# Embedding lookups, pairwise feature dot products and a three-layer scoring network

A Trainium2 kernel in raw Bass, and a series of changes to it. Each change is traced through the code, then its result is given.

The kernel scores 2048 samples in eight blocks of two 128-sample tiles, with raw semaphores ordering five engine queues. Rows of 22 features are fetched by indirect DMA into `gathered` and transposed on the tensor engine, while ten features are looked up by matmuls of `high` and `low` table halves against one-hots kept in a three-slot ring, `onehot`. The scalar engine copies both kinds of result out of PSUM into `embT`, from which the tensor engine takes each sample's pairwise dot products into `dots`. The vector and scalar engines move those into `pairs`, and three dense layers turn `pairs` into one score per sample. The layers of block `k - 1` are interleaved with the lookups and transposes of block `k`, and counts such as `onehot_ready`, `lookups`, `turned` and `rows_ready` grow by a fixed number per block.

## The inputs

The reference program's inputs, by name, type and shape:

~~~text
dense_ctx: float32 [2048, 16]
ids: int32 [2048, 32]
tbl_0: float32 [1250, 128]
tbl_1: float32 [12500, 128]
tbl_2: float32 [12500, 128]
tbl_3: float32 [1000, 128]
tbl_4: float32 [1000, 128]
tbl_5: float32 [1000, 128]
tbl_6: float32 [125000, 128]
tbl_7: float32 [1000, 128]
tbl_8: float32 [1250, 128]
tbl_9: float32 [12500, 128]
tbl_10: float32 [12500, 128]
tbl_11: float32 [1250, 128]
tbl_12: float32 [12500, 128]
tbl_13: float32 [1000, 128]
tbl_14: float32 [1250, 128]
tbl_15: float32 [1250, 128]
tbl_16: float32 [1250, 128]
tbl_17: float32 [12500, 128]
tbl_18: float32 [12500, 128]
tbl_19: float32 [1000, 128]
tbl_20: float32 [1000, 128]
tbl_21: float32 [1000, 128]
tbl_22: float32 [1250, 128]
tbl_23: float32 [12500, 128]
tbl_24: float32 [1250, 128]
tbl_25: float32 [1250, 128]
tbl_26: float32 [1250, 128]
tbl_27: float32 [1250, 128]
tbl_28: float32 [1250, 128]
tbl_29: float32 [1000, 128]
tbl_30: float32 [1250, 128]
tbl_31: float32 [1250, 128]
W_top1: float32 [512, 512]
b_top1: float32 [512]
W_top2: float32 [512, 256]
b_top2: float32 [256]
W_top3: float32 [256, 1]
~~~

## The kernel

This version passes the check below.

~~~python
from contextlib import ExitStack
import concourse.bass as bass
from concourse import mybir
F32 = mybir.dt.float32
F16 = mybir.dt.float16
F32R = mybir.dt.float32r
I32 = mybir.dt.int32
ALU = mybir.AluOpType
ACT = mybir.ActivationFunctionType
P = 128
BATCH = 2048
FEATS = 32
DENSE = 16
TILES = BATCH // P
BLOCK_TILES = 2
BLOCKS = TILES // BLOCK_TILES
BS = BLOCK_TILES * P
LAST = BLOCKS - 1
FIRST_TILE = slice(0, P)
SECOND_TILE = slice(P, BS)
GROUP = 4
LOOKED = (3, 4, 5, 7, 13, 19, 20, 21, 29, 0)
CHUNKS = (8,) * 9 + (10,)
RP = 125
MAX_CHUNKS = max(CHUNKS)
GATHERED = tuple(f for f in range(FEATS) if f not in LOOKED)
ORDER = GATHERED + LOOKED
NG = len(GATHERED)
NL = len(LOOKED)
RING = 3
RAW = 3
FIRST_TURNS = 4
GROUPS = -(-NG // GROUP)
CHUNK_AT = [sum(CHUNKS[:j]) for j in range(NL + 1)]
SLOT_CHUNKS = [max(CHUNKS[j::RING]) for j in range(RING)]
SLOT_AT = [sum(SLOT_CHUNKS[:j]) for j in range(RING + 1)]
ALIKE = [(j, j + CHUNKS.count(CHUNKS[j])) for j in range(NL) if j == 0 or CHUNKS[j] != CHUNKS[j - 1]]
LOOKED_BANKS = -(-NL // 2)
QUADS = 4
QT = P // QUADS
PLANES = 6
WHOLE = ((0, 32, 26, 6, 0),
         (1, 32, 20, 6, 0),
         (2, 32, 0, 6, 0),
         (3, 32, 6, 2, 0))
ON_TOP = ((0, 1, 1, 1, 5),
          (1, 8, 2, 6, 0),
          (2, 20, 14, 6, 0),
          (3, 14, 8, 6, 0))
DENSE_AT = (3, 16, 2)
H1 = 512
H2 = 256
C1 = H1 // P
C2 = H2 // P
SECOND_TURNS = C1 - (GROUPS - FIRST_TURNS)
assert SECOND_TURNS + 4 == GROUPS
DMA = 16
def group(g):
    return range(g * GROUP, min((g + 1) * GROUP, NG))
def turns_after_lookup(j):
    return [j // 2] if j % 2 == 1 and j // 2 < FIRST_TURNS else []
def turns_after_chunk(c):
    return ((0, FIRST_TURNS + c),) if FIRST_TURNS + c < GROUPS else ((1, FIRST_TURNS + c - GROUPS),)
def build(nc, ids, lookup_ids, lookup_counts, row_counts, first_rows, tables, dense, eye, w1, b1, w2, b2, w3, out):
    with ExitStack() as ctx:
        def sb(name, shape, dt=F32):
            return ctx.enter_context(nc.sbuf_tensor(name, shape, dt))
        def pb(name, shape):
            return ctx.enter_context(nc.psum_tensor(name, shape, F32))
        def sem(name):
            return ctx.enter_context(nc.semaphore(name))
        ids_sb = sb("ids_sb", [P, TILES, FEATS], I32)
        counts_sb = sb("counts_sb", [P, 2, FEATS])
        rows_all = sb("rows_all", [P, TILES, FEATS], I32)
        rows = [sb(f"rows{h}", [P, FEATS], I32) for h in range(2)]
        gathered = sb("gathered", [P, 2, NG, P])
        lookup_counts_sb = sb("lookup_counts_sb", [BLOCKS * NL, 2])
        lookup_row = sb("lookup_row", [BLOCKS * NL, BS], F16)
        lookup_rows = nc.dram_tensor("lookup_rows", (BLOCKS, NL * BS), F16).ap()
        row_sb = sb("row_sb", [P, NL, BS], F16)
        first_rows_sb = sb("first_rows_sb", [P, len(ALIKE)])
        onehot = sb("onehot", [P, SLOT_AT[RING], BS], F32R)
        high = sb("high", [P, CHUNK_AT[NL] * P], F32R)
        low = sb("low", [P, CHUNK_AT[NL] * P], F32R)
        embT = sb("embT", [P, BS, FEATS])
        pairs = sb("pairs", [P, PLANES, BS])
        lookup_sb = pairs[0:BLOCKS * NL, 0, :].bitcast(I32)
        lookup_wrapped = pairs[0:BLOCKS * NL, 1, :]
        wrapped = pairs[:, 2:4, :].rearrange("p r b -> p (r b)").rearrange("p (t f) -> p t f", f=FEATS)
        eye_sb = sb("eye_sb", [P, P])
        w1_place = sb("w1_place", [P, RAW * MAX_CHUNKS * P])
        w1_sb = w1_place[:, 0:PLANES * H1].rearrange("p (r n) -> p r n", r=PLANES)
        raw = w1_place[0:RP].rearrange("p (s n) -> p s n", s=RAW)
        w2_sb = sb("w2_sb", [P, C1, H2])
        w3_sb = sb("w3_sb", [P, C2])
        b1_sb = sb("b1_sb", [P, C1])
        b2_sb = sb("b2_sb", [P, C2])
        h1T = sb("h1T", [P, C1, BS])
        h2T = sb("h2T", [P, C2, BS])
        y_sb = sb("y_sb", [P, TILES])
        dots = pb("dots", [P, QT, FEATS])
        trans = [pb(f"trans{k}", [P, GROUP, P]) for k in range(2)]
        hidden = [pb(f"hidden{k}", [P, H1]) for k in range(2)]
        looked = [pb(f"looked{k}", [P, 2, BS]) for k in range(2)]
        y_ps = hidden[0][:, BS:BS + BLOCK_TILES]
        ids_loaded = sem("ids_loaded")
        lookup_ids_loaded = sem("lookup_ids_loaded")
        index_step = sem("index_step")
        rows_ready = sem("rows_ready")
        lookup_step = sem("lookup_step")
        lookup_stored = sem("lookup_stored")
        row_loaded = sem("row_loaded")
        rows_shifted = sem("rows_shifted")
        first_rows_loaded = sem("first_rows_loaded")
        raw_loaded = [sem(f"raw_loaded{k}") for k in range(RAW)]
        high_done = sem("high_done")
        low_done = sem("low_done")
        onehot_ready = sem("onehot_ready")
        lookups = sem("lookups")
        looked_free = sem("looked_free")
        admitted = sem("admitted")
        eye_loaded = sem("eye_loaded")
        dense_in = sem("dense_in")
        weights_loaded = sem("weights_loaded")
        got = [[sem(f"got{h}_{q}") for q in range(GROUPS)] for h in range(2)]
        turned = sem("turned")
        trans_free = sem("trans_free")
        dotted = sem("dotted")
        whole_dve = sem("whole_dve")
        whole_act = sem("whole_act")
        pairs_dve = sem("pairs_dve")
        pairs_act = sem("pairs_act")
        layer_out = sem("layer_out")
        relu_done = sem("relu_done")
        y_out = sem("y_out")
        y_moved = sem("y_moved")
        stored = sem("stored")
        def move_dots(copy, h, quads, parts):
            for s in quads:
                for c, n, m, cols, r in parts:
                    inst = copy(
                        pairs[32 * c:32 * c + n, r:r + cols, h * P + s * QT:h * P + (s + 1) * QT].rearrange(
                            "p r t -> p t r"),
                        dots[32 * s:32 * s + n, :, m:m + cols])
            return inst
        block = ctx.enter_context(nc.Block())
        @block.sync
        def _(sp):
            sp.dma_start(ids_sb[:], ids.rearrange("(p t) f -> p t f", t=TILES)).then_inc(ids_loaded, DMA)
            sp.dma_start(lookup_sb, lookup_ids).then_inc(lookup_ids_loaded, DMA)
            for j, f in enumerate(LOOKED):
                if j >= RAW:
                    sp.wait_ge(low_done, j - RAW + 1)
                src = tables[f].rearrange("(p c) d -> p (c d)", c=CHUNKS[j])
                for p0, p1 in ((0, RP // 16 * 16), (RP // 16 * 16, RP)):
                    sp.dma_start(raw[p0:p1, j % RAW, 0:CHUNKS[j] * P], src[p0:p1, :]).then_inc(raw_loaded[j % RAW], DMA)
            sp.wait_ge(low_done, NL)
            for dst, src in ((w1_sb, w1), (w2_sb[:], w2), (w3_sb[:], w3), (b1_sb[:], b1), (b2_sb[:], b2)):
                sp.dma_start(dst, src).then_inc(weights_loaded, DMA)
            def load_dense(k):
                sp.wait_ge(dotted, 2 * k + 1)
                c, n, r = DENSE_AT
                sp.dma_start(pairs[32 * c + n:32 * c + n + DENSE, r:r + 1, :], dense[bass.ds(k, 1), :, :].rearrange(
                    "o f b -> f o b")).then_inc(dense_in, DMA)
            with sp.Fori(0, LAST) as k:
                sp.wait_ge(onehot_ready, NL * (k + 1))
                sp.dma_start(row_sb[:], lookup_rows[bass.ds(k + 1, 1), :].broadcast_to([P, NL * BS]).rearrange(
                    "p (j b) -> p j b", j=NL)).then_inc(row_loaded, DMA)
                load_dense(k)
            load_dense(LAST)
            sp.wait_ge(y_moved, BLOCKS + 1)
            sp.dma_start(out.rearrange("(p t) o -> p (t o)", t=TILES), y_sb[:]).then_inc(stored, DMA)
            sp.wait_ge(stored, DMA)
        @block.gpsimd
        def _(pool):
            def one_block(k, first):
                for h in range(BLOCK_TILES):
                    pool.wait_ge(rows_ready, 2 * k + (h + 1))
                    pool.sem_inc(admitted)
                    for q in range(GROUPS):
                        if not first:
                            pool.wait_ge(turned, 2 * GROUPS * (k - 1) + (GROUPS * h + q + 1))
                            pool.sem_inc(admitted)
                        for g in group(q):
                            f = GATHERED[g]
                            nc.gpsimd.indirect_dma_start(
                                out=gathered[:, h, g, :], out_offset=None, in_=tables[f],
                                in_offset=bass.IndirectOffsetOnAxis(ap=rows[h][:, f:f + 1], axis=0),
                            ).then_inc(got[h][q], DMA)
            one_block(0, True)
            with pool.Fori(1, BLOCKS) as k:
                one_block(k, False)
        @block.vector
        def _(dve):
            dve.sem_inc(y_moved)
            step = 0
            def tile_rows(step, t0, t1):
                nrows, last = (counts_sb[:, n:n + 1, :].broadcast_to([P, t1 - t0, FEATS]) for n in range(2))
                nc.vector.scalar_tensor_tensor(wrapped[:, t0:t1], ids_sb[:, t0:t1], 0.0, nrows, ALU.is_lt,
                                               ALU.mult).then_inc(index_step, 1)
                dve.wait_ge(index_step, step + 1)
                nc.vector.tensor_tensor(wrapped[:, t0:t1], wrapped[:, t0:t1], ids_sb[:, t0:t1],
                                        ALU.add).then_inc(index_step, 1)
                dve.wait_ge(index_step, step + 2)
                nc.vector.scalar_tensor_tensor(rows_all[:, t0:t1], wrapped[:, t0:t1], 0.0, last, ALU.max,
                                               ALU.min).then_inc(index_step, 1)
                dve.wait_ge(index_step, step + 3)
            dve.wait_ge(ids_loaded, 2 * DMA)
            tile_rows(0, 0, 2)
            for h in range(2):
                nc.vector.tensor_copy(rows[h][:], rows_all[:, h, :]).then_inc(rows_ready, 1)
            dve.wait_ge(lookup_ids_loaded, 2 * DMA)
            nc.vector.tensor_scalar(lookup_wrapped, lookup_sb, 0.0, lookup_counts_sb[:, 0:1], ALU.is_lt,
                                    ALU.mult).then_inc(lookup_step, 1)
            dve.wait_ge(lookup_step, 1)
            nc.vector.tensor_tensor(lookup_wrapped, lookup_wrapped, lookup_sb, ALU.add).then_inc(lookup_step, 1)
            dve.wait_ge(lookup_step, 2)
            nc.vector.tensor_scalar(lookup_row[:], lookup_wrapped, 0.0, lookup_counts_sb[:, 1:2], ALU.max,
                                    ALU.min).then_inc(lookup_step, 1)
            tile_rows(3, 2, TILES)
            dve.wait_ge(lookup_step, 3)
            nc.vector.memset(pairs[96:P, 2:PLANES, :], 0.0).then_inc(pairs_dve, 1)
            def split_low(j):
                dve.wait_ge(high_done, j + 1)
                part = slice(CHUNK_AT[j] * P, CHUNK_AT[j + 1] * P)
                nc.vector.tensor_tensor(low[0:RP, part], raw[:, j % RAW, 0:CHUNKS[j] * P],
                                        high[0:RP, part].bitcast(F32), ALU.subtract).then_inc(low_done, 1)
            def make_onehot(j):
                for c in range(CHUNKS[j]):
                    inst = nc.vector.tensor_scalar(onehot[0:RP, SLOT_AT[j % RING] + c, :], row_sb[0:RP, j, :],
                                                   float(c), None, ALU.is_equal)
                inst.then_inc(onehot_ready, 1)
            def next_rows(k, h):
                for q in range(GROUPS):
                    dve.wait_ge(got[h][q], len(group(q)) * DMA * (k + 1))
                nc.vector.tensor_copy(rows[h][:], rows_all[:, bass.ds(2 * k + (2 + h), 1), :].rearrange(
                    "p o f -> p (o f)")).then_inc(rows_ready, 1)
            def other_onehots(k):
                for j in range(RING + 1, NL):
                    dve.wait_ge(lookups, NL * k + (j - RING + 1))
                    make_onehot(j)
            def first_onehots(k, after_lookups=True):
                dve.wait_ge(row_loaded, DMA * (k + 1))
                for n, (j0, j1) in enumerate(ALIKE):
                    inst = nc.vector.tensor_scalar(row_sb[:, j0:j1, :], row_sb[:, j0:j1, :],
                                                   first_rows_sb[:, n:n + 1], None, ALU.subtract)
                inst.then_inc(rows_shifted, 1)
                dve.wait_ge(rows_shifted, k + 1)
                if after_lookups:
                    dve.wait_ge(lookups, NL * k)
                for j in range(RING):
                    make_onehot(j)
            def next_onehot(k):
                dve.wait_ge(lookups, NL * k + 1)
                make_onehot(RING)
            def move_dots_of(k, h):
                dve.wait_ge(dotted, 2 * k + (h + 1))
                move_dots(nc.vector.tensor_copy, h, (0, 1), WHOLE).then_inc(whole_dve, 1)
                dve.wait_ge(whole_dve, 2 * k + (h + 1))
                move_dots(nc.vector.tensor_copy, h, (0, 1), ON_TOP).then_inc(pairs_dve, 1)
            def move_results(k):
                dve.wait_ge(y_out, k + 1)
                nc.vector.tensor_copy(y_sb[:, bass.ds(2 * k, 2)], y_ps).then_inc(y_moved, 1)
            for j in range(RING):
                split_low(j)
            dve.wait_ge(first_rows_loaded, DMA)
            first_onehots(0, False)
            for j in range(RING, NL):
                split_low(j)
                dve.wait_ge(lookups, j - RING + 1)
                make_onehot(j)
            next_rows(0, 0)
            first_onehots(1)
            move_dots_of(0, 0)
            move_dots_of(0, 1)
            next_rows(0, 1)
            next_onehot(1)
            with dve.Fori(1, LAST) as k:
                other_onehots(k)
                next_rows(k, 0)
                first_onehots(k + 1)
                move_dots_of(k, 0)
                move_results(k - 1)
                next_onehot(k + 1)
                move_dots_of(k, 1)
                next_rows(k, 1)
            other_onehots(LAST)
            move_dots_of(LAST, 0)
            move_results(LAST - 1)
            move_dots_of(LAST, 1)
            move_results(LAST)
        @block.scalar
        def _(act):
            act.dma_start(counts_sb[:], row_counts).then_inc(ids_loaded, DMA)
            act.dma_start(lookup_counts_sb[:], lookup_counts).then_inc(lookup_ids_loaded, DMA)
            act.dma_start(first_rows_sb[:], first_rows).then_inc(first_rows_loaded, DMA)
            act.dma_start(eye_sb[:], eye).then_inc(eye_loaded, DMA)
            act.sem_inc(pairs_act)
            act.sem_inc(trans_free, 2)
            act.sem_inc(looked_free, 2)
            def round_high(j):
                act.wait_ge(raw_loaded[j % RAW], 2 * DMA * (j // RAW + 1))
                nc.scalar.copy(high[0:RP, CHUNK_AT[j] * P:CHUNK_AT[j + 1] * P],
                               raw[:, j % RAW, 0:CHUNKS[j] * P]).then_inc(high_done, 1)
            round_high(0)
            act.wait_ge(lookup_step, 3)
            act.dma_start(lookup_rows.rearrange("k (j b) -> (k j) b", j=NL), lookup_row[:]).then_inc(lookup_stored, DMA)
            round_high(1)
            round_high(2)
            act.wait_ge(lookup_stored, DMA)
            act.dma_start(row_sb[:], lookup_rows[0:1, :].broadcast_to([P, NL * BS]).rearrange(
                "p (j b) -> p j b", j=NL)).then_inc(row_loaded, DMA)
            round_high(3)
            def move_turned(k, h, g):
                act.wait_ge(turned, 2 * GROUPS * k + (GROUPS * h + g + 1))
                places = group(g)
                nc.scalar.copy(
                    embT[:, h * P:(h + 1) * P, places[0]:places[-1] + 1].rearrange("p b f -> p f b"),
                    trans[g % 2][:, 0:len(places), :]).then_inc(trans_free, 1)
            def lookups_and_turns(k, with_highs=False):
                for j in range(NL):
                    if with_highs and j + RING + 1 < NL:
                        round_high(j + RING + 1)
                    if j % 2 == 1 or j == NL - 1:
                        first = j // 2 * 2
                        act.wait_ge(lookups, NL * k + (j + 1))
                        nc.scalar.copy(embT[:, :, NG + first:NG + j + 1].rearrange("p b f -> p f b"),
                                       looked[j // 2 % 2][:, 0:j + 1 - first, :]).then_inc(looked_free, 1)
                    for g in turns_after_lookup(j):
                        move_turned(k, 0, g)
            def relu(rnd, u, cols=slice(0, BS)):
                c, (dst, bias) = (u, (h1T, b1_sb)) if u < C1 else (u - C1, (h2T, b2_sb))
                act.wait_ge(layer_out, (C1 + C2) * rnd + (u + 1))
                nc.scalar.activation(dst[:, c, cols], hidden[u % 2][:, cols], ACT.Relu,
                                     bias=bias[:, c:c + 1]).then_inc(relu_done, 1)
            def move_dots_of(k, h):
                act.wait_ge(dotted, 2 * k + (h + 1))
                move_dots(nc.scalar.copy, h, (2, 3), WHOLE).then_inc(whole_act, 1)
                act.wait_ge(whole_act, 2 * k + (h + 1))
                move_dots(nc.scalar.copy, h, (2, 3), ON_TOP).then_inc(pairs_act, 1)
            def layers_and_turns(k):
                for c in range(C1):
                    relu(k - 1, c)
                    for h, g in turns_after_chunk(c):
                        move_turned(k, h, g)
                move_dots_of(k, 0)
                move_turned(k, 1, SECOND_TURNS)
                relu(k - 1, C1)
                move_turned(k, 1, SECOND_TURNS + 1)
                relu(k - 1, C1 + 1)
                move_turned(k, 1, SECOND_TURNS + 2)
            lookups_and_turns(0, True)
            for g in range(FIRST_TURNS, GROUPS):
                move_turned(0, 0, g)
            move_dots_of(0, 0)
            for g in range(GROUPS):
                move_turned(0, 1, g)
            move_dots_of(0, 1)
            act.wait_ge(weights_loaded, 5 * DMA)
            with act.Fori(1, LAST) as k:
                lookups_and_turns(k)
                layers_and_turns(k)
                move_turned(k, 1, GROUPS - 1)
                move_dots_of(k, 1)
            lookups_and_turns(LAST)
            layers_and_turns(LAST)
            for c in range(C1):
                relu(LAST, c, FIRST_TILE)
                if c == C1 - 2:
                    move_turned(LAST, 1, GROUPS - 1)
            move_dots_of(LAST, 1)
            for c in range(C2):
                relu(LAST, C1 + c, FIRST_TILE)
            for u in range(C1 + C2):
                relu(BLOCKS, u, SECOND_TILE)
        @block.tensor
        def _(pe):
            pe.wait_ge(eye_loaded, DMA)
            def look_up(k, j):
                bank, half = j // 2 % 2, j % 2
                if half == 0:
                    pe.wait_ge(looked_free, LOOKED_BANKS * k + (j // 2 + 1 + (LOOKED_BANKS % 2 if j == 0 else 0)))
                pe.wait_ge(onehot_ready, NL * k + (j + 1))
                for c in range(CHUNKS[j]):
                    at = (CHUNK_AT[j] + c) * P
                    for part in (high, low):
                        inst = nc.tensor.matmul(looked[bank][:, half, :], part[0:RP, at:at + P],
                                                onehot[0:RP, SLOT_AT[j % RING] + c, :],
                                                start=(c == 0 and part is high),
                                                stop=(c == CHUNKS[j] - 1 and part is low))
                inst.then_inc(lookups, 1)
            def turn(k, h, g):
                pe.wait_ge(got[h][g], len(group(g)) * DMA * (k + 1))
                pe.wait_ge(trans_free, 2 * GROUPS * k + (GROUPS * h + g + 1))
                for j, place in enumerate(group(g)):
                    inst = nc.tensor.transpose(trans[g % 2][:, j, :], gathered[:, h, place, :], eye_sb[:])
                inst.then_inc(turned, 1)
            def dot(k, h):
                pe.wait_ge(looked_free, LOOKED_BANKS * k + (LOOKED_BANKS + 2))
                pe.wait_ge(trans_free, 2 * GROUPS * k + (GROUPS * (h + 1) + 2))
                pe.wait_ge(pairs_dve, 2 * k + (h + 1))
                pe.wait_ge(pairs_act, 2 * k + (h + 1))
                for t in range(QT):
                    for s in range(QUADS):
                        e = embT[:, h * P + s * QT + t, :]
                        inst = nc.tensor.matmul(dots[32 * s:32 * s + 32, t, :], e, e, start=True, stop=True)
                inst.then_inc(dotted, 1)
            def layer1(rnd, c, cols=slice(0, BS)):
                if c >= 2:
                    pe.wait_ge(relu_done, (C1 + C2) * rnd + (c - 1))
                for r in range(PLANES):
                    inst = nc.tensor.matmul(hidden[c % 2][:, cols], w1_sb[:, r, c * P:(c + 1) * P],
                                            pairs[:, r, cols], start=(r == 0), stop=(r == PLANES - 1))
                inst.then_inc(layer_out, 1)
            def layer2(rnd, c, cols=slice(0, BS)):
                pe.wait_ge(relu_done, (C1 + C2) * rnd + C1)
                for r in range(C1):
                    inst = nc.tensor.matmul(hidden[c % 2][:, cols], w2_sb[:, r, c * P:(c + 1) * P],
                                            h1T[:, r, cols], start=(r == 0), stop=(r == C1 - 1))
                inst.then_inc(layer_out, 1)
            def layer3(rnd):
                pe.wait_ge(relu_done, (C1 + C2) * (rnd + 1))
                for h in range(BLOCK_TILES):
                    for r in range(C2):
                        inst = nc.tensor.matmul(y_ps[:, h:h + 1], h2T[:, r, h * P:(h + 1) * P], w3_sb[:, r:r + 1],
                                                start=(r == 0), stop=(r == C2 - 1))
                inst.then_inc(y_out, 1)
            def wait_pairs(tiles, blocks):
                pe.wait_ge(pairs_dve, tiles + 1)
                pe.wait_ge(pairs_act, tiles + 1)
                pe.wait_ge(dense_in, DMA * blocks)
            for j in range(NL):
                pe.wait_ge(low_done, j + 1)
                look_up(0, j)
                for g in turns_after_lookup(j):
                    turn(0, 0, g)
            for g in range(FIRST_TURNS, GROUPS):
                turn(0, 0, g)
            dot(0, 0)
            for g in range(GROUPS):
                turn(0, 1, g)
            dot(0, 1)
            look_up(1, 0)
            pe.wait_ge(weights_loaded, 5 * DMA)
            def block_before(k):
                for j in range(1, NL):
                    look_up(k, j)
                    for g in turns_after_lookup(j):
                        turn(k, 0, g)
                wait_pairs(2 * k, k)
                pe.wait_ge(y_moved, k)
                for c in range(C1):
                    layer1(k - 1, c)
                    for h, g in turns_after_chunk(c):
                        turn(k, h, g)
                dot(k, 0)
                turn(k, 1, SECOND_TURNS)
                layer2(k - 1, 0)
                turn(k, 1, SECOND_TURNS + 1)
                layer2(k - 1, 1)
                turn(k, 1, SECOND_TURNS + 2)
            with pe.Fori(1, LAST) as k:
                block_before(k)
                turn(k, 1, GROUPS - 1)
                look_up(k + 1, 0)
                layer3(k - 1)
                dot(k, 1)
            block_before(LAST)
            layer3(LAST - 1)
            wait_pairs(TILES - 1, BLOCKS)
            pe.wait_ge(y_moved, BLOCKS)
            for c in range(C1):
                layer1(LAST, c, FIRST_TILE)
                if c == C1 - 2:
                    turn(LAST, 1, GROUPS - 1)
            dot(LAST, 1)
            for c in range(C2):
                layer2(LAST, c, FIRST_TILE)
            wait_pairs(TILES, BLOCKS)
            pe.wait_ge(relu_done, (C1 + C2) * BLOCKS)
            for c in range(C1):
                layer1(BLOCKS, c, SECOND_TILE)
            for c in range(C2):
                layer2(BLOCKS, c, SECOND_TILE)
            layer3(BLOCKS)
def pair_rows():
    import numpy as np
    lies = {}
    for c, n, m, cols, r in WHOLE + ON_TOP:
        for row in range(n):
            for col in range(cols):
                lies[32 * c + row, r + col] = (row, m + col)
    where = {f: n for n, f in enumerate(ORDER)}
    first = {}
    for at, pair in lies.items():
        first.setdefault(frozenset(pair), at)
    place = np.full((P, PLANES), -1)
    at = 0
    for a in range(FEATS):
        for b in range(a + 1, FEATS):
            place[first[frozenset((where[a], where[b]))]] = at
            at += 1
    c, n, r = DENSE_AT
    place[32 * c + n:32 * c + n + DENSE, r] = at + np.arange(DENSE)
    return place
def kernel(**inputs):
    import concourse.bacc as bacc
    import numpy as np
    from concourse.bass_utils import run_bass_kernel_spmd
    tables = [np.ascontiguousarray(inputs[f"tbl_{f}"]) for f in range(FEATS)]
    w_top1 = np.asarray(inputs["W_top1"])
    counts = np.array([t.shape[0] for t in tables], np.float32)
    arrays = {
        "ids": np.ascontiguousarray(inputs["ids"]),
        "lookup_ids": np.ascontiguousarray(
            np.asarray(inputs["ids"])[:, LOOKED].reshape(P, BLOCKS, BLOCK_TILES, NL).transpose(1, 3, 2, 0)
        ).reshape(BLOCKS * NL, BS),
        "lookup_counts": np.tile(np.stack([counts, counts - 1], 1)[list(LOOKED)], (BLOCKS, 1)),
        "first_rows": np.arange(P, dtype=np.float32)[:, None] * np.array([CHUNKS[j] for j, _ in ALIKE], np.float32),
        "row_counts": np.ascontiguousarray(np.broadcast_to(np.stack([counts, counts - 1]), (P, 2, FEATS))),
        "dense": np.ascontiguousarray(
            np.asarray(inputs["dense_ctx"]).reshape(P, BLOCKS, BLOCK_TILES, DENSE).transpose(1, 3, 2, 0)
        ).reshape(BLOCKS, DENSE, BS),
        "eye": np.eye(P, dtype=np.float32),
        "w1": np.ascontiguousarray(np.pad(w_top1, ((0, 1), (0, 0)))[pair_rows()]),
        "b1": np.ascontiguousarray(np.asarray(inputs["b_top1"]).reshape(C1, P).T),
        "w2": np.ascontiguousarray(np.asarray(inputs["W_top2"]).reshape(C1, P, H2).transpose(1, 0, 2)),
        "b2": np.ascontiguousarray(np.asarray(inputs["b_top2"]).reshape(C2, P).T),
        "w3": np.ascontiguousarray(np.asarray(inputs["W_top3"]).reshape(C2, P).T),
    }
    for f, table in enumerate(tables):
        arrays[f"tbl_{f}"] = table
    nc = bacc.Bacc("TRN2", target_bir_lowering=False, num_devices=1)
    ap = {n: nc.dram_tensor(n, a.shape, mybir.dt.from_np(a.dtype), kind="ExternalInput").ap()
          for n, a in arrays.items()}
    out = nc.dram_tensor("y", (BATCH, 1), F32, kind="ExternalOutput").ap()
    build(nc, ap["ids"], ap["lookup_ids"], ap["lookup_counts"], ap["row_counts"], ap["first_rows"],
          [ap[f"tbl_{f}"] for f in range(FEATS)], ap["dense"], ap["eye"],
          ap["w1"], ap["b1"], ap["w2"], ap["b2"], ap["w3"], out)
    return run_bass_kernel_spmd(nc, [arrays], core_ids=[0]).results[0]["y"]
~~~

## The check

Each version is built for the chip and then run in the instruction-level simulator with its race detector on. The run must end, and the outputs must be finite and agree with the reference within bounds. A version can fail by a data race (a PSUM bank conflict among them), a semaphore race, a deadlock, NaN or inf, wrong values, a read of memory that it has not written, or a refusal by the build. The simulator fills memory that was never written with NaN and refuses most reads of bytes that still belong to an earlier tile.

## Change 1, to the kernel above

~~~diff
--- before.py
+++ after.py
@@ -236,7 +236,7 @@
                 nc.vector.tensor_copy(rows[h][:], rows_all[:, bass.ds(2 * k + (2 + h), 1), :].rearrange(
                     "p o f -> p (o f)")).then_inc(rows_ready, 1)
             def other_onehots(k):
-                for j in range(RING + 1, NL):
+                for j in range(RING, NL):
                     dve.wait_ge(lookups, NL * k + (j - RING + 1))
                     make_onehot(j)
             def first_onehots(k, after_lookups=True):
@@ -250,9 +250,6 @@
                     dve.wait_ge(lookups, NL * k)
                 for j in range(RING):
                     make_onehot(j)
-            def next_onehot(k):
-                dve.wait_ge(lookups, NL * k + 1)
-                make_onehot(RING)
             def move_dots_of(k, h):
                 dve.wait_ge(dotted, 2 * k + (h + 1))
                 move_dots(nc.vector.tensor_copy, h, (0, 1), WHOLE).then_inc(whole_dve, 1)
@@ -274,14 +271,12 @@
             move_dots_of(0, 0)
             move_dots_of(0, 1)
             next_rows(0, 1)
-            next_onehot(1)
             with dve.Fori(1, LAST) as k:
                 other_onehots(k)
                 next_rows(k, 0)
                 first_onehots(k + 1)
                 move_dots_of(k, 0)
                 move_results(k - 1)
-                next_onehot(k + 1)
                 move_dots_of(k, 1)
                 next_rows(k, 1)
             other_onehots(LAST)
~~~

The change drops `next_onehot`, and `other_onehots` now starts at `RING`, so the vector engine makes that one-hot at the start of a block's own pass. Two things are to be checked: whether the `onehot_ready` increments still arrive in the order and number that `look_up` counts, and whether the tensor engine can finish `look_up(k, 0)` before `make_onehot(RING)` of that block is issued.

Ahead of its loop the vector engine makes ten one-hots for block 0, and `first_onehots(1)` adds three, so `onehot_ready` stands at 13. Iteration `k` adds seven from `other_onehots(k)` and three from `first_onehots(k + 1)`; `other_onehots(LAST)` adds the last seven. That is 80, ten per block in order of `j`, so `NL * k + (j + 1)` belongs to table `j` of block `k`, as `look_up` counts it.

`make_onehot(RING)` rewrites slot 0 after `lookups` reaches 10k + 1, the end of `look_up(k, 0)`. That lookup needs `onehot_ready` at 10k + 1, supplied by `first_onehots(k)`, and `looked_free` at 5k + 2, the initial 2 plus five copies for each earlier block. Apart from `whole_dve`, which the vector engine raises itself, the vector steps in between wait for `dot(k - 1, 1)`, for tensor work before it, or for gathers of block k - 1. The tensor queue holds that dot and `look_up(k, 0)` ahead of `look_up(k, 3)`, the first user of the moved one-hot, so every wait can be met.

Verdict: it passes the check.

Result: the version passed the check.

## Change 2, to the kernel above

~~~diff
--- before.py
+++ after.py
@@ -231,8 +231,7 @@
                                                    float(c), None, ALU.is_equal)
                 inst.then_inc(onehot_ready, 1)
             def next_rows(k, h):
-                for q in range(GROUPS):
-                    dve.wait_ge(got[h][q], len(group(q)) * DMA * (k + 1))
+                dve.wait_ge(turned, 2 * GROUPS * k + GROUPS * (h + 1))
                 nc.vector.tensor_copy(rows[h][:], rows_all[:, bass.ds(2 * k + (2 + h), 1), :].rearrange(
                     "p o f -> p (o f)")).then_inc(rows_ready, 1)
             def other_onehots(k):
~~~

The change makes `next_rows` wait on one count of `turned` in place of the counts of `got[h][q]` for every group. Two things are to be checked: whether that count implies that every gather reading `rows[h]` for the block has completed, and whether the tensor engine can reach that count without anything the vector engine does only after the wait.

`turned` rises once per `turn`, on its last transpose, and the Trainium skill's TensorE page states that matmuls complete in program order. The tensor queue runs `turn(k, 0, 0)` to `turn(k, 0, 5)` and then the six of the second tile, so 12k + 6(h + 1) marks the end of `turn(k, h, 5)`. Each of the six turns first waits for `got[h][g]` at `len(group(g)) * DMA * (k + 1)`, so all 22 gathers reading `rows[h]` have completed.

For `h` = 0 in the loop, `turn(k, 0, 5)` stands behind lookups needing `onehot_ready` up to 10k + 10, from `other_onehots(k)`. It also stands behind `pairs_dve` at 2k + 1, from `move_dots_of(k - 1, 1)`, and `y_moved` at k; all three come earlier on the vector queue. Its `trans_free` of 12k + 6 needs the four moves in `lookups_and_turns(k)`. In block 0 the lookups ahead of it have finished one-hots, and the turns ahead of it wait for gathers and scalar copies. For `h` = 1, `move_dots_of(k, 1)` has already waited for `dot(k, 1)`, issued after `turn(k, 1, 5)`.

Verdict: it passes the check.

Result: the version passed the check.

## Change 3, on top of change 1

~~~diff
--- before.py
+++ after.py
@@ -312,9 +312,9 @@
                 nc.scalar.copy(
                     embT[:, h * P:(h + 1) * P, places[0]:places[-1] + 1].rearrange("p b f -> p f b"),
                     trans[g % 2][:, 0:len(places), :]).then_inc(trans_free, 1)
-            def lookups_and_turns(k, with_highs=False):
+            def lookups_and_turns(k, first=False):
                 for j in range(NL):
-                    if with_highs and j + RING + 1 < NL:
+                    if first and j + RING + 1 < NL:
                         round_high(j + RING + 1)
                     if j % 2 == 1 or j == NL - 1:
                         first = j // 2 * 2
~~~

The change renames the parameter `with_highs` of `lookups_and_turns` to `first`, in the signature and in the test before `round_high`. Two things are to be checked: whether `round_high` is still issued once for each table from `RING + 1` to `NL - 1`, in order and in block 0 alone, and whether each copy from `looked` to `embT` still starts at the right column.

`lookups_and_turns(0, True)` enters with `first` true, but the body assigns `first = j // 2 * 2` to the same name at every odd `j`. At `j` = 0 and 1 tables 4 and 5 are rounded, and then the name becomes 0. That is false, so `j` = 2 and 3 skip `round_high(6)` and `round_high(7)`. At `j` = 3 it becomes 2, so `j` = 4 and 5 round tables 8 and 9.

The copies read `first` directly after the assignment, with 0, 2, 4, 6 and 8 at `j` = 1, 3, 5, 7 and 9. Their columns `NG + first` are right.

`high_done` is 6 after table 5, and `low_done` at 6 admits the load of table 8. `round_high(8)` then supplies the seventh increment. `split_low(6)` waits only for `high_done` at 7, so it goes on and reads `high[0:RP, part].bitcast(F32)` at chunks 48 to 55, which belong to the skipped `round_high(6)` and were never written. Block 0 also yields eight increments where `split_low(8)` needs nine, but that call stands behind `split_low(6)`.

Verdict: it reads memory that it has not written, or goes out of bounds.

Result: the version read memory that it had not written, or went out of bounds.

~~~text
RuntimeError: Attempt to read data for sbuf tensor high (id: 17) accessed memory that's uninitialized
~~~
